# A change to a kernel

A Trainium2 kernel in raw Bass. Each change is traced through the code before it is run; then its result is given, and at the end why.

## The inputs

From the reference program:

~~~python
kernel_name = 'mk_vit_tower_cls_d1_tok_img1024_r4_10d520'
~~~

The reference program's inputs, by name, type and shape:

~~~text
x: float32 [64, 96, 96, 3]
cls_tok: float32 [1, 1, 256]
L0_tok_W_proj: float32 [256, 768]
L0_tok_b_proj: float32 [256]
L0_tok_pos_emb: float32 [36, 256]
L0_attn_Wq: float32 [4, 256, 256]
L0_attn_bq: float32 [4, 256]
L0_attn_Wk: float32 [4, 256, 256]
L0_attn_bk: float32 [4, 256]
L0_attn_Wv: float32 [4, 256, 256]
L0_attn_bv: float32 [4, 256]
L0_attn_Wo: float32 [4, 256, 256]
L0_attn_bo: float32 [4, 256]
L0_attn_ln1_s: float32 [4, 256]
L0_attn_ln1_b: float32 [4, 256]
L0_attn_W1: float32 [4, 256, 1024]
L0_attn_b1: float32 [4, 1024]
L0_attn_W2: float32 [4, 1024, 256]
L0_attn_b2: float32 [4, 256]
L0_attn_ln2_s: float32 [4, 256]
L0_attn_ln2_b: float32 [4, 256]
L0_ffn_weight: float32 [256, 256]
L0_ffn_bias: float32 [256]
~~~

## The kernel

This version passes the check below. Parts that the changes do not touch are left out, as marked.

~~~python
from contextlib import ExitStack
import concourse.bass as bass
import concourse.mybir as mybir
F32 = mybir.dt.float32
F16 = mybir.dt.float16
BF16 = mybir.dt.bfloat16
ALU = mybir.AluOpType
ACT = mybir.ActivationFunctionType
AX = mybir.AxisListType
R_MAX = bass.bass_isa.ReduceOp.max
P = 128
IMAGES = 64
GRID = 6
PATCHES = GRID * GRID
SEQ = PATCHES + 1
D = 256
DC = D // P
FF = 1024
FC = FF // P
PATCH_DIM = 16 * 16 * 3
KC = PATCH_DIM // P
LAYERS = 4
TILES = 5
TILE_IMAGES = 13
COLS = TILE_IMAGES * SEQ
PCOLS = TILE_IMAGES * PATCHES
ITEMS = LAYERS * TILES
FIRST_IMAGE = [min(t * TILE_IMAGES, IMAGES - TILE_IMAGES) for t in range(TILES)]
HALF = KC // 2
W_SCALE = 64.0
W_OFF = {"q": 0, "k": 512, "v": 1024, "o": 1536, "1": 2048, "2": 4096}
W_OUT = {"q": D, "k": D, "v": D, "o": D, "1": FF, "2": D}
W_COLS = 6144
CHUNK = 1024
BLOCK_CHUNKS = W_COLS // CHUNK
PROJ_COLS = KC * D
V_OFF = {"bq": 0, "bk": 2, "bv": 4, "bo": 6, "b2": 8, "s1": 10, "t1": 12, "s2": 14, "t2": 16, "b1": 18}
V_COLS = 26
C_PROJ, C_POS, C_CLS, C_FFN = 0, DC, DC + DC * PATCHES, 2 * DC + DC * PATCHES
C_COLS = 3 * DC + DC * PATCHES
EPS_IN = 1e-5
EPS_BLOCK = 1e-6
EPS_Z = 1e-6
ROUND = 12582912.0
LOOP_FROM, LOOP_TO = 4, 19
FIRST_STEP, LAST_STEP = -2, ITEMS + 1
FIRST_CHUNKS = {-2: (0,), -1: (1,), 0: (2, 3), 1: (4, 5), 2: (6, 7), 3: (8,)}
EXP_SET = "natural_log_exp_and_others"
GELU_SET = "gelu_apprx_tanh_and_others"
class Item:
    def __init__(self, base, layer0, kk):
        self.base, self.kk = base, kk
        self.tile = kk % TILES
        self.layer = layer0 + kk // TILES
        self.live = 0 <= kk < ITEMS
        self.last_block = kk >= ITEMS - TILES
    def count(self, per_item=1, part=None):
        return self.base * per_item + (self.kk * per_item + (per_item if part is None else part))
class Step:
    def __init__(self, k, base=0, layer0=0):
        self.k, self.base, self.layer0 = k, base, layer0
        self.embeds = k + 2 if k + 2 < TILES else None
        self.norms = k + 1 if 0 <= k + 1 < TILES else None
        self.splits = k + 3 if k + 3 < TILES else None
    def chunks(self, urgent=None):
        if urgent is not None and urgent != (self.k == LOOP_FROM + TILES - 1):
            return ()
        if self.k < LOOP_FROM:
            return FIRST_CHUNKS[self.k]
        return (self.base + (self.k + 5),) if self.k < LOOP_TO else ()
    def item(self, behind):
        return Item(self.base, self.layer0, self.k - behind)
    def final(self, behind):
        it = self.item(behind)
        return it.tile if it.live and it.last_block and self.k >= LOOP_TO else None
def run_steps(engine, step, last=LAST_STEP):
    for k in range(FIRST_STEP, LOOP_FROM):
        step(Step(k))
    with engine.Fori(0, (LOOP_TO - LOOP_FROM) // TILES) as layer:
        for k in range(LOOP_FROM, LOOP_FROM + TILES):
            step(Step(k, layer * TILES, layer))
    for k in range(LOOP_TO, last + 1):
        step(Step(k))
def vit_tower(nc, patches, w_proj, w_blocks, w_ffn, vectors, constants, out):
    ctx = ExitStack()
    with ctx:
        def sbuf(name, shape, dtype=F32):
            return ctx.enter_context(nc.sbuf_tensor(name, shape, dtype))
        def sem(name):
            return ctx.enter_context(nc.semaphore(name))
        h_spill = nc.dram_tensor("h_spill", [P, TILES, DC * COLS], F32, kind="Internal").ap()
# ... lines 92 to 102 left out
        m_hi = sbuf("m_hi", [P, DC, COLS], F16)
        m_lo = sbuf("m_lo", [P, DC, COLS], F16)
        m_sum = sbuf("m_sum", [P, DC, COLS])
        g_hi = sbuf("g_hi", [P, FC, COLS], F16)
        g_lo = sbuf("g_lo", [P, FC, COLS], F16)
# ... lines 108 to 117 left out
        stat_hi = [sbuf(f"stat_hi{i}", [P, COLS], F16) for i in (1, 2)]
        stat_lo = [sbuf(f"stat_lo{i}", [P, COLS], F16) for i in (1, 2)]
        small = sbuf("small", [P, 16])
        emb_sq = sbuf("emb_sq", [P, DC, COLS])
        def region(layer, start, shape, dtype=F32):
            n = 1
            for s in shape:
                n *= s
            wide = 2 if dtype == F32 else 1
            at = layer * 2 * W_COLS + 2 * start
            ap = weights[:, at:at + n * wide].bitcast(dtype)
            names = "abc"[:len(shape)]
            if len(shape) == 1:
                return ap
            spec = " ".join(names)
            return ap.rearrange(f"p ({spec}) -> p {spec}", **dict(zip(names[:-1], shape)))
# ... lines 134 to 146 left out
        f_hi = region(0, wide + COLS, (COLS,), F16)
        f_lo = region(0, wide + 2 * COLS, (COLS,), F16)
# ... lines 149 to 152 left out
        banks = [ctx.enter_context(nc.psum_tensor(f"bank{i}", [P, 512], F32)) for i in range(8)]
        ring = [b[:, 0:COLS] for b in banks[0:4]]
        v_bank = [b[:, 0:COLS] for b in banks[4:6]]
        mean_bank, var_bank = banks[6][:, 0:COLS], banks[7][:, 0:COLS]
# ... lines 157 to 160 left out
        w_hi_done, w_lo_done = sem("w_hi_done"), sem("w_lo_done")
# ... lines 162 to 171 left out
        fin = {s: sem("fin_" + s) for s in ("h2", "sum", "hi", "lo", "mean", "yc", "sq", "sum2", "hi2", "lo2", "var", "ln", "r", "z", "bias")}
        x_hi_done, x_lo_done = sem("x_hi_done"), sem("x_lo_done")
        q_mm, k_mm, v_mm = sem("q_mm"), sem("k_mm"), sem("v_mm")
        q_out, k_out = sem("q_out"), sem("k_out")
# ... lines 176 to 183 left out
        n1 = {s: sem("n1_" + s) for s in ("half", "y", "sum", "hi", "lo", "mean", "yc", "sq", "sum2", "hi2", "lo2", "var", "ln", "r", "t")}
        n2 = {s: sem("n2_" + s) for s in ("y", "sum", "hi", "lo", "mean", "yc", "sq", "sum2", "hi2", "lo2", "var", "ln", "r", "t")}
        m_hi_done, m_lo_done, m_sum_done = sem("m_hi_done"), sem("m_lo_done"), sem("m_sum_done")
        g_mm, g_full_done, g_hi_done, g_lo_done = sem("g_mm"), sem("g_full_done"), sem("g_hi_done"), sem("g_lo_done")
        f_mm, f_gelu = sem("f_mm"), sem("f_gelu")
# ... lines 189 to 193 left out
        prev, last_item = Item(0, 0, ITEMS - 2), Item(0, 0, ITEMS - 1)
        def need(engine, s, item, per_item=1, part=None):
            engine.wait_ge(s, item.count(per_item, part))
        def vcol(item, name, chunk):
            return vec[:, bass.ds(item.layer * V_COLS + (V_OFF[name] + chunk), 1)]
        def by_image(ap):
            return ap.rearrange("p c (i s) -> p c i s", s=SEQ)
        def per_image(sums):
            return sums[:, :, :].unsqueeze(3).to_broadcast([P, DC, TILE_IMAGES, SEQ])
        def both(stat_ap):
            return stat_ap.unsqueeze(1).to_broadcast([P, DC, COLS])
        FIRST_STAGED = 2 + sum(len(c) for c in FIRST_CHUNKS.values())
        def staged(m, step_load=False):
            if step_load or m >= FIRST_STAGED:
                return stage_w[:, 1, :], ld_w_step, (m - (FIRST_STAGED - 1)) * 16
            cols = PROJ_COLS // 2 if m < 2 else CHUNK
            return stage_w[:, m % 2, 0:cols], ld_w[m % 2], 16 * (m // 2 + 1)
        def split_places(m, in_loop):
            if not in_loop and m < 2:
                at = m * PROJ_COLS // 2
                return proj_hl[:, at:at + PROJ_COLS // 2], proj_hl[:, PROJ_COLS + at:PROJ_COLS + at + PROJ_COLS // 2]
            at = (m - 2) * (2 * CHUNK)
            return weights[:, bass.ds(at, CHUNK)], weights[:, bass.ds(at + CHUNK, CHUNK)]
        block = ctx.enter_context(nc.Block())
        @block.sync
        def _(sp):
            def load_weights(m, in_loop=False):
                dst, landed, _ = staged(0 if in_loop else m, in_loop)
                if in_loop or m >= FIRST_STAGED:
                    sp.wait_ge(w_lo_done, m)
                    sp.wait_ge(w_hi_done, m)
                elif m >= 2:
                    sp.wait_ge(w_lo_done, m - 1)
                    sp.wait_ge(w_hi_done, m - 1)
                if not in_loop and m < 2:
# ... lines 229 to 232 left out
            def load_patches(t, half):
                at = FIRST_IMAGE[t] * PATCHES
                if t > 0:
                    sp.wait_ge(img_lo_done[half], t)
                    sp.wait_ge(img_hi_done, 2 * (t - 1) + half + 1)
                ks = slice(half * HALF, (half + 1) * HALF)
                sp.dma_start(img[:, ks, :], patches[:, ks, at:at + PCOLS]).then_inc(ld_img[half], 16)
# ... lines 240 to 261 left out
            run_steps(sp, step, LOOP_TO - 1)
            sp.wait_ge(w_lo_done, 2 + LAYERS * BLOCK_CHUNKS)
            sp.wait_ge(w_hi_done, 2 + LAYERS * BLOCK_CHUNKS)
            sp.dma_start(stage_w[:, 1, 0:DC * D], w_ffn).then_inc(ld_w_step, 16)
            sp.wait_ge(spilled[0], 16 * ((TILES + 1) // 2))
            sp.wait_ge(spilled[1], 16 * (TILES // 2))
            sp.wait_ge(f_mm, 2 * 2 * TILES)
            sp.dma_start(h_in, h_spill.rearrange("p t (c n) -> p t c n", c=DC)).then_inc(h_back, 16)
            for t in range(TILES):
# ... lines 271 to 276 left out
        def _(pe):
            mm = nc.tensor.matmul
            def three_passes(dst, w_hi, w_lo, a_hi, a_lo, first, last):
                mm(dst, w_hi, a_hi, start=first, stop=False)
                mm(dst, w_hi, a_lo, start=False, stop=False)
                return mm(dst, w_lo, a_hi, start=False, stop=last)
            def project(dst, item, name, chunk, a_hi, a_lo, rows, part=None):
                for r in part or range(rows):
                    chunk_at, col = divmod(W_OFF[name] + r * W_OUT[name] + chunk * P, CHUNK)
                    at = 2 * CHUNK * chunk_at + col
                    w_hi = weights[:, bass.ds(item.layer * (2 * W_COLS) + at, P)]
                    w_lo = weights[:, bass.ds(item.layer * (2 * W_COLS) + (at + CHUNK), P)]
                    done = three_passes(dst, w_hi, w_lo, a_hi[:, r, :], a_lo[:, r, :], r == 0, r == rows - 1)
                return done
            def mean(dst, hi, lo):
                mm(dst, mean_w[:, :], hi, start=True, stop=False)
                return mm(dst, mean_w[:, :], lo, start=False, stop=True)
            def free(*holders):
                for item, s, per_item, part in holders:
                    if item.live:
                        need(pe, s, item, per_item, part)
                        return
            def project_patches(t, half, i1):
                pe.wait_ge(img_lo_done[half], t + 1)
                pe.wait_ge(img_hi_done, 2 * t + half + 1)
                if t == 0:
                    pe.wait_ge(w_lo_done, half + 1)
                if t > 0 and half == 0:
                    pe.wait_ge(embedded, t)
# ... lines 306 to 314 left out
            def step(st):
# ... lines 316 to 321 left out
                if st.norms is not None:
# ... lines 323 to 326 left out
                    elif u > 0:
                        pe.wait_ge(tok["yc"], u)
                    mean(mean_bank, emb_hi, emb_lo).then_inc(tok["mean"], 1)
                if st.embeds is not None:
                    project_patches(st.embeds, 1, i1)
                def first_mean():
                    need(pe, n1["lo"], i2)
                    if i4.live:
                        need(pe, n2["yc"], i4)
                    else:
                        pe.wait_ge(tok["yc"], st.norms + 1)
                    mean(mean_bank, stat_hi[0][:, :], stat_lo[0][:, :]).then_inc(n1["mean"], 1)
                def second_variance():
                    need(pe, n2["lo2"], i4)
                    if fin_before is not None:
                        pe.wait_ge(fin["ln"], fin_before + 1)
                    else:
                        need(pe, n1["ln"], i3)
                    mean(var_bank, stat_hi[1][:, :].bitcast(BF16), stat_lo[1][:, :]).then_inc(n2["var"], 1)
                qk = (("q", q_mm, q_out, i4, f_gelu), ("k", k_mm, k_out, i2, o_gelu))
                for j, (name, s, read, before, gelu) in enumerate(qk):
                    if i0.live:
                        a_hi, a_lo = x_hi[:, i0.tile], x_lo[:, i0.tile]
                        if j == 0:
                            need(pe, x_hi_done, i0, 2)
                            need(pe, x_lo_done, i0, 2)
                            if st.k > LOOP_FROM:
                                pe.wait_ge(w_lo_done, st.base + (st.k + 7))
                            elif st.k == 0:
                                pe.wait_ge(w_lo_done, 2 + 2)
                        for c in range(DC):
                            free((i3, g_hi_done, FC, 5 + 2 * j + c), (before, gelu, 2, c + 1), (i1, read, 2, c + 1))
                            project(ring[2 * j + c], i0, name, c, a_hi, a_lo, DC).then_inc(s, 1)
                    if j == 0 and st.norms is not None:
                        pe.wait_ge(tok["lo2"], st.norms + 1)
                        if i3.live:
                            need(pe, n1["ln"], i3)
                        elif st.norms > 0:
                            pe.wait_ge(tok["ln"], st.norms)
                        mean(var_bank, emb_hi.bitcast(BF16), emb_lo).then_inc(tok["var"], 1)
                    if j == 0 and i2.live:
                        first_mean()
                    if j == 1 and i4.live:
                        second_variance()
                if i0.live:
                    if st.embeds is not None:
                        pe.wait_ge(embedded, st.embeds + 1)
                    elif i1.live:
                        need(pe, kv_done, i1, 2)
                    for c in range(DC):
                        project(v_bank[c], i0, "v", c, a_hi, a_lo, DC).then_inc(v_mm, 1)
                if i3.live:
                    need(pe, g_lo_done, i3, 4)
                    need(pe, g_hi_done, i3, FC)
                    free((i0, q_out, 2, 1), (i3, g_hi_done, FC, 5))
                    project(ring[0], i3, "2", 0, g_hi, g_lo, FC, range(FC // 2))
                    if st.k == LOOP_FROM - 1:
                        pe.wait_ge(w_lo_done, 2 + BLOCK_CHUNKS)
                if i2.live:
                    need(pe, n1["lo2"], i2)
                    if i4.live:
                        need(pe, n2["ln"], i4)
                    else:
                        pe.wait_ge(tok["ln"], st.norms + 1)
                    mean(var_bank, stat_hi[0][:, :].bitcast(BF16), stat_lo[0][:, :]).then_inc(n1["var"], 1)
                if i3.live:
                    for c in st.chunks(urgent=True):
                        pe.wait_ge(w_lo_done, c + 3)
                    project(ring[0], i3, "2", 0, g_hi, g_lo, FC, range(FC // 2, FC)).then_inc(f_mm, 1)
                def w2_second_chunk():
                    free((i0, q_out, 2, 2), (i3, g_hi_done, FC, 6))
                    project(ring[1], i3, "2", 1, g_hi, g_lo, FC).then_inc(f_mm, 1)
                def output_projection():
                    need(pe, v_lo_done, i1)
                    for c in range(DC):
                        free((i0, k_out, 2, c + 1), (i3, g_hi_done, FC, 7 + c))
                        project(ring[2 + c], i1, "o", c, v_hi, v_lo, DC).then_inc(o_mm, 1)
                if i1.live and st.k >= ITEMS:
                    output_projection()
# ... lines 406 to 409 left out
                if i2.live:
                    need(pe, m_lo_done, i2, 2)
                    if st.k == 2:
                        pe.wait_ge(w_lo_done, 2 + 4)
                for j in range(FC):
                    if i2.live:
# ... lines 416 to 419 left out
                        else:
                            need(pe, g_hi_done, i2, FC, j - 3)
                        project(ring[j % 4], i2, "1", j, m_hi, m_lo, DC).then_inc(g_mm, 1)
                    if j == 1 and fin_tile is not None:
                        pe.wait_ge(fin["lo"], fin_tile + 1)
                        need(pe, n1["yc"], i2)
                        mean(mean_bank, f_hi, f_lo).then_inc(fin["mean"], 1)
                    if j == 3 and i3.live:
                        need(pe, n2["lo"], i3)
                        if fin_tile is not None:
                            pe.wait_ge(fin["yc"], fin_tile + 1)
                        else:
                            need(pe, n1["yc"], i2)
                        mean(mean_bank, stat_hi[1][:, :], stat_lo[1][:, :]).then_inc(n2["mean"], 1)
                if fin_tile is not None:
                    pe.wait_ge(fin["lo2"], fin_tile + 1)
                    need(pe, n1["ln"], i2)
                    mean(var_bank, f_hi.bitcast(BF16), f_lo).then_inc(fin["var"], 1)
            run_steps(pe, step)
            need(pe, n2["lo2"], prev)
            pe.wait_ge(fin["ln"], TILES - 2)
            mean(var_bank, stat_hi[1][:, :].bitcast(BF16), stat_lo[1][:, :]).then_inc(n2["var"], 1)
            need(pe, g_lo_done, last_item, 4)
            need(pe, g_hi_done, last_item, FC)
            project(ring[0], last_item, "2", 0, g_hi, g_lo, FC).then_inc(f_mm, 1)
            pe.wait_ge(ffn_rows, 1)
            need(pe, kv_done, last_item, 2)
            mm(banks[4][:, 0:1], ones32[:, :], small[:, 0:1], start=True, stop=True).then_inc(ffn_mean, 1)
            pe.wait_ge(fin["lo"], TILES - 1)
            need(pe, n2["yc"], prev)
            mean(mean_bank, f_hi, f_lo).then_inc(fin["mean"], 1)
            project(ring[1], last_item, "2", 1, g_hi, g_lo, FC).then_inc(f_mm, 1)
            pe.wait_ge(fin["lo2"], TILES - 1)
            need(pe, n2["ln"], prev)
            mean(var_bank, f_hi.bitcast(BF16), f_lo).then_inc(fin["var"], 1)
            need(pe, n2["lo"], last_item)
            pe.wait_ge(fin["yc"], TILES - 1)
            mean(mean_bank, stat_hi[1][:, :], stat_lo[1][:, :]).then_inc(n2["mean"], 1)
            need(pe, n2["lo2"], last_item)
            pe.wait_ge(fin["ln"], TILES - 1)
            mean(var_bank, stat_hi[1][:, :].bitcast(BF16), stat_lo[1][:, :]).then_inc(n2["var"], 1)
            pe.wait_ge(fin["lo"], TILES)
            need(pe, n2["yc"], last_item)
            mean(mean_bank, f_hi, f_lo).then_inc(fin["mean"], 1)
            pe.wait_ge(fin["lo2"], TILES)
            need(pe, n2["ln"], last_item)
            mean(var_bank, f_hi.bitcast(BF16), f_lo).then_inc(fin["var"], 1)
            pe.wait_ge(ffn_done, 2)
            for t in range(TILES):
# ... lines 469 to 480 left out
        def _(act):
            run = nc.scalar.activation
            def split_hi(m, in_loop=False):
                src, landed, value = staged(m, in_loop)
                act.wait_ge(landed, value)
                run(split_places(m, in_loop)[0], src, ACT.Copy, scale=W_SCALE).then_inc(w_hi_done, 1)
            def split_patches_hi(t, half):
                if t == 0:
                    split_hi(half)
                act.wait_ge(ld_img[half], 16 * (t + 1))
                if t > 0:
                    act.wait_ge(tok_mm, 2 * (t - 1) + half + 1)
                ks = slice(half * HALF, (half + 1) * HALF)
                run(img_hi[:, ks, :], img[:, ks, :], ACT.Copy).then_inc(img_hi_done, 1)
            def final_rstd(t):
                act.wait_ge(fin["var"], t + 1)
                run(f_stat, var_bank, ACT.Ln, bias=small[:, 14:15]).then_inc(fin["ln"], 1)
                act.wait_ge(fin["ln"], t + 1)
                run(f_stat, f_stat, ACT.Exp, scale=-0.5).then_inc(fin["r"], 1)
            def final_square(t):
                act.wait_ge(fin["yc"], t + 1)
                if t > 0:
                    act.wait_ge(fin["sum2"], t)
                run(f_sq, z[:, t], ACT.Square).then_inc(fin["sq"], 1)
                run(h_out[:, t, 0], h_out[:, t, 0], ACT.Identity, bias=const[:, C_FFN:C_FFN + 1]).then_inc(fin["bias"], 1)
            def second_rstd(item):
                need(act, n2["var"], item)
                run(stat[1][:, :], var_bank, ACT.Ln, bias=small[:, 15:16]).then_inc(n2["ln"], 1)
                need(act, n2["ln"], item)
                run(stat[1][:, :], stat[1][:, :], ACT.Exp, scale=-0.5).then_inc(n2["r"], 1)
            def step(st):
# ... lines 512 to 514 left out
                    nc.scalar.preload_act_table_set(EXP_SET)
                if st.k == FIRST_STEP:
                    for half in range(2):
                        split_patches_hi(0, half)
                if fin_before is not None:
                    final_rstd(fin_before)
                if st.k == LOOP_FROM:
                    for parity in range(2):
                        act.wait_ge(spilled[parity], 16 * ((TILES + 1 - parity) // 2))
                for c in st.chunks(urgent=True):
                    split_hi(c + 2, in_loop=True)
                if i1.live:
                    need(act, den_done, i1)
                    run(den, den, ACT.Ln, bias=small[:, 15:16]).then_inc(den_ln, 1)
                    need(act, den_ln, i1)
                    run(den, den, ACT.Exp, scale=-1.0).then_inc(rz_done, 1)
                def value_hi():
                    need(act, v_done, i1)
                    if i2.live:
                        need(act, o_mm, i2, 2)
                    run(v_hi[:, :, :], den, ACT.Copy).then_inc(v_hi_done, 1)
# ... lines 536 to 547 left out
                for name, chan, s, dst, done, prior in (("bq", 0, q_mm, q_e, q_out, q_done), ("bk", 2, k_mm, k_e, k_out, kvsum_done)):
                    if i0.live:
                        if i1.live:
                            need(act, prior, i1)
                        for c in range(DC):
                            need(act, s, i0, 2, c + 1)
                            run(dst[:, c], ring[chan + c], ACT.Identity, bias=vcol(i0, name, c),
                                scale=1 / W_SCALE).then_inc(done, 1)
                    if chan == 0 and i2.live:
                        need(act, n1["yc"], i2)
                        run(branch[0][:, :, :], y[0][:, :, :], ACT.Square).then_inc(n1["sq"], 1)
                if st.norms is not None:
                    act.wait_ge(tok["var"], u + 1)
                    run(emb_stat[u % 2], var_bank, ACT.Ln, bias=small[:, 14:15]).then_inc(tok["ln"], 1)
                    act.wait_ge(tok["ln"], u + 1)
                    run(emb_stat[u % 2], emb_stat[u % 2], ACT.Exp, scale=-0.5).then_inc(tok["r"], 1)
                    act.wait_ge(tok["t"], u + 1)
                    for c in range(DC):
                        run(x_hi[:, u, c], emb_c[:, c], ACT.Copy).then_inc(x_hi_done, 1)
                if i4.live:
                    second_rstd(i4)
# ... lines 569 to 575 left out
                if i4.live and fin_tile is None:
                    for c in range(DC):
                        need(act, n2["t"], i4, 2, c + 1)
                        run(x_hi[:, i4.tile, c], y[1][:, c], ACT.Identity, bias=vcol(i4, "t2", c)).then_inc(x_hi_done, 1)
                if i2.live:
                    need(act, n1["var"], i2)
                    run(stat[0][:, :], var_bank, ACT.Ln, bias=small[:, 15:16]).then_inc(n1["ln"], 1)
                    need(act, n1["ln"], i2)
                    run(stat[0][:, :], stat[0][:, :], ACT.Exp, scale=-0.5).then_inc(n1["r"], 1)
# ... lines 585 to 589 left out
                if i2.live:
                    for c in range(DC):
                        need(act, n1["t"], i2, 2, c + 1)
                        run(m_hi[:, c], y[0][:, c], ACT.Identity, bias=vcol(i2, "t1", c)).then_inc(m_hi_done, 1)
                if i1.live:
                    nc.scalar.preload_act_table_set(GELU_SET)
                def w2_gelu():
                    if i4.live:
                        need(act, n2["sum2"], i4)
                    for c in range(DC):
                        need(act, f_mm, i3, 2, c + 1)
                        run(branch[1][:, c], ring[c], ACT.Gelu_apprx_tanh, bias=vcol(i3, "b2", c),
                            scale=1 / W_SCALE).then_inc(f_gelu, 1)
                def output_gelus():
                    if i2.live:
                        need(act, n1["sum2"], i2)
                    for c in range(DC):
                        need(act, o_mm, i1, 2, c + 1)
                        run(branch[0][:, c], ring[2 + c], ACT.Gelu_apprx_tanh, bias=vcol(i1, "bo", c),
                            scale=1 / W_SCALE).then_inc(o_gelu, 1)
                    need(act, o_gelu, i1, 2)
                    run(branch[0][:, :, :], branch[0][:, :, :], ACT.Gelu_apprx_tanh).then_inc(o_gelu2, 1)
# ... lines 612 to 663 left out
        def _(dve):
            tt, ts, stt = nc.vector.tensor_tensor, nc.vector.tensor_scalar, nc.vector.scalar_tensor_tensor
            def split_lo(m, in_loop=False):
                src, landed, value = staged(m, in_loop)
                hi, lo = split_places(m, in_loop)
                dve.wait_ge(w_hi_done, m + 1)
                dve.wait_ge(landed, value)
                stt(out=lo, in0=src, scalar=W_SCALE, in1=hi, op0=ALU.mult, op1=ALU.subtract).then_inc(w_lo_done, 1)
            def split(src, hi, lo, s_hi, s_lo, value):
                nc.vector.tensor_copy(hi, src).then_inc(s_hi, 1)
                dve.wait_ge(s_hi, value)
                tt(lo, src, hi, ALU.subtract).then_inc(s_lo, 1)
# ... lines 676 to 680 left out
            def add_bias_to_positions():
                dve.wait_ge(ld_const, 32)
                for c in range(DC):
                    src = const[:, C_POS + c * PATCHES:C_POS + (c + 1) * PATCHES]
                    ts(pos[:, c], src, const[:, C_PROJ + c:C_PROJ + c + 1], None, ALU.add).then_inc(pos_done, 1)
                for layer in range(LAYERS):
                    at = layer * V_COLS + V_OFF["bv"]
                    ts(vec64[:, layer * DC:(layer + 1) * DC], vec[:, at:at + DC], W_SCALE, None,
                       ALU.mult).then_inc(pos_done, 1)
            def split_patches_lo(t):
                dve.wait_ge(img_hi_done, 2 * t + 1)
                dve.wait_ge(ld_img[0], 16 * (t + 1))
                tt(img_lo[:, 0:HALF, :], img[:, 0:HALF, :], img_hi[:, 0:HALF, :], ALU.subtract).then_inc(img_lo_done[0], 1)
            def embed(t):
# ... lines 695 to 706 left out
                last.then_inc(embedded, 1)
            def scaled(item, which, n):
                for c in range(DC):
                    stt(out=y[which][:, c], in0=y[which][:, c], scalar=vcol(item, ("s1", "s2")[which], c),
                        in1=stat[which][:, :], op0=ALU.mult, op1=ALU.mult).then_inc(n["t"], 1)
            def shifted_lo(item, which, hi, lo, hi_done, hi_count, lo_done):
                for c in range(DC):
                    dve.wait_ge(hi_done, hi_count(c))
                    stt(out=lo[:, c], in0=y[which][:, c], scalar=vcol(item, ("t1", "t2")[which], c),
                        in1=hi[:, c], op0=ALU.add, op1=ALU.subtract).then_inc(lo_done, 1)
            def final_split(t):
                dve.wait_ge(fin["sum"], t + 1)
                split(f_stat, f_hi, f_lo, fin["hi"], fin["lo"], t + 1)
            def final_centre(t):
                dve.wait_ge(fin["mean"], t + 1)
                tt(z[:, t], h_out[:, t], both(mean_bank), ALU.subtract).then_inc(fin["yc"], 1)
            def final_split2(t):
                dve.wait_ge(fin["sum2"], t + 1)
                split(f_stat, f_hi.bitcast(BF16), f_lo, fin["hi2"], fin["lo2"], t + 1)
            def final_scale(t):
                dve.wait_ge(fin["r"], t + 1)
                tt(z[:, t], z[:, t], both(f_stat), ALU.mult).then_inc(fin["z"], 1)
            def final_max(t):
                dve.wait_ge(fin["z"], t + 1)
                nc.vector.tensor_reduce(small[:, 1 + t:2 + t], z[:, t], AX.XY, ALU.max,
                                        apply_absolute_value=True).then_inc(zmax_done, 1)
            def attention_residual(item):
                dve.wait_ge(h_back, 16)
                for c in range(DC):
                    need(dve, n2["t"], item, 2, c + 1)
                    stt(out=h_out[:, item.tile, c], in0=y[1][:, c], scalar=vcol(item, "t2", c),
                        in1=h_in[:, item.tile, c], op0=ALU.add, op1=ALU.add).then_inc(fin["h2"], 1)
            def step(st):
                i0, i1, i2, i3, i4 = (st.item(b) for b in range(5))
# ... lines 741 to 746 left out
                if st.norms is not None:
                    u = st.norms
                    if u > 0:
                        dve.wait_ge(x_lo_done, 2 * u)
                    dve.wait_ge(tok["mean"], u + 1)
                    tt(emb_c, emb_y[u % 2], both(mean_bank), ALU.subtract).then_inc(tok["yc"], 1)
                def values():
                    need(dve, num_done, i1)
                    need(dve, rz_done, i1)
                    stt(out=den, in0=q_r, scalar=1 / W_SCALE, in1=den, op0=ALU.mult, op1=ALU.mult).then_inc(v_done, 1)
                def value_lo():
                    need(dve, v_hi_done, i1)
                    need(dve, v_done, i1)
                    tt(v_lo[:, :, :], den, v_hi[:, :, :], ALU.subtract).then_inc(v_lo_done, 1)
# ... lines 761 to 770 left out
                    embed(st.embeds)
                if i2.live:
                    need(dve, n1["mean"], i2)
                    tt(y[0][:, :, :], y[0][:, :, :], both(mean_bank), ALU.subtract).then_inc(n1["yc"], 1)
                if i1.live and st.k >= LOOP_FROM:
                    values()
                if st.k == LOOP_FROM:
                    for parity in range(2):
                        dve.wait_ge(spilled[parity], 16 * ((TILES + 1 - parity) // 2))
                for c in st.chunks(urgent=True):
                    split_lo(c + 2, in_loop=True)
                def positive_and_negative(e, r, out_s, pos_s, neg_s):
                    need(dve, out_s, i0, 2)
                    ts(r, e, 0.0, 1.0, ALU.max, ALU.add).then_inc(pos_s, 1)
                    ts(e, e, 0.0, None, ALU.min).then_inc(neg_s, 1)
                if i0.live:
                    if i1.live:
                        need(dve, v_done, i1)
                    positive_and_negative(q_e, q_r, q_out, q_pos, q_neg)
                if i2.live:
                    need(dve, n1["sum2"], i2)
                    split(stat[0][:, :], stat_hi[0][:, :].bitcast(BF16), stat_lo[0][:, :], n1["hi2"], n1["lo2"], i2.count())
                if i1.live and st.k >= ITEMS:
                    value_lo()
                if i0.live:
                    positive_and_negative(k_e, k_r, k_out, k_pos, k_neg)
                if st.norms is not None:
                    dve.wait_ge(tok["r"], u + 1)
                    tt(emb_c, emb_c, both(emb_stat[u % 2]), ALU.mult).then_inc(tok["t"], 1)
                if st.embeds is not None:
                    t = st.embeds
                    dve.wait_ge(tok["sum"], t + 1)
# ... lines 803 to 810 left out
                if i0.live:
                    for e, r, pos_s, exp_s, done in ((q_e, q_r, q_pos, q_exp, q_done), (k_e, k_r, k_pos, k_exp, k_done)):
                        need(dve, exp_s, i0)
                        need(dve, pos_s, i0)
                        stt(out=r, in0=e, scalar=-1.0, in1=r, op0=ALU.add, op1=ALU.add).then_inc(done, 1)
                if i1.live and LOOP_FROM <= st.k < ITEMS:
                    value_lo()
                if i4.live and fin_tile is None:
                    ahead = Item(i4.base, i4.layer, i4.kk + TILES)
                    shifted_lo(i4, 1, x_hi[:, i4.tile], x_lo[:, i4.tile], x_hi_done, lambda c: ahead.count(2, c + 1), x_lo_done)
                if i2.live:
                    need(dve, n1["r"], i2)
                    scaled(i2, 0, n1)
                if i0.live:
                    need(dve, k_done, i0)
                    nc.vector.tensor_reduce(k_sum[:, :, :], by_image(k_r), AX.X, ALU.add).then_inc(ksum_done, 1)
                    for c in range(DC):
                        need(dve, v_mm, i0, 2, c + 1)
                        stt(out=k_e[:, c], in0=v_bank[c], scalar=vec64[:, bass.ds(i0.layer * DC + c, 1)],
                            in1=k_r[:, c], op0=ALU.add, op1=ALU.mult).then_inc(kv_done, 1)
                if fin_tile is not None:
                    attention_residual(i4)
                if i2.live:
                    shifted_lo(i2, 0, m_hi, m_lo, m_hi_done, lambda c: i2.count(2, c + 1), m_lo_done)
                if i0.live:
                    need(dve, kv_done, i0, 2)
                    nc.vector.tensor_reduce(kv_sum[:, :, :], by_image(k_e), AX.X, ALU.add).then_inc(kvsum_done, 1)
                    need(dve, ksum_done, i0)
                    need(dve, q_done, i0)
                    tt(by_image(den), by_image(q_r), per_image(k_sum), ALU.mult).then_inc(den_done, 1)
                for c in st.chunks(urgent=False):
                    split_lo(c + 2, st.k >= LOOP_FROM)
                if fin_before is not None:
# ... lines 844 to 847 left out
                if i3.live:
                    need(dve, n2["sum"], i3)
                    split(stat[1][:, :], stat_hi[1][:, :], stat_lo[1][:, :], n2["hi"], n2["lo"], i3.count())
                def g_low(pair):
                    need(dve, g_hi_done, i2, FC, 2 * pair + 2)
                    tt(g_lo[:, 2 * pair:2 * pair + 2], g_full[:, pair % 2], g_hi[:, 2 * pair:2 * pair + 2],
                       ALU.subtract).then_inc(g_lo_done, 1)
                if i2.live:
                    g_low(0)
# ... lines 857 to 859 left out
                    g_low(1)
                if i3.live:
                    need(dve, n2["mean"], i3)
                    tt(y[1][:, :, :], y[1][:, :, :], both(mean_bank), ALU.subtract).then_inc(n2["yc"], 1)
                if i2.live:
                    g_low(2)
                if i1.live:
                    need(dve, n1["sum"], i1)
                    split(stat[0][:, :], stat_hi[0][:, :], stat_lo[0][:, :], n1["hi"], n1["lo"], i1.count())
                if fin_tile is not None:
                    final_split2(fin_tile)
                if i2.live:
                    g_low(3)
                if i3.live:
                    need(dve, n2["sum2"], i3)
                    split(stat[1][:, :], stat_hi[1][:, :].bitcast(BF16), stat_lo[1][:, :], n2["hi2"], n2["lo2"], i3.count())
            run_steps(dve, step)
            w32 = stage_w[:, 1, 0:DC * D]
            dve.wait_ge(ld_w_step, 16 * (LOOP_TO - LOOP_FROM + 1))
            nc.vector.tensor_reduce(small[:, 0:1], w32, AX.X, ALU.add, apply_absolute_value=True).then_inc(ffn_rows, 1)
            final_scale(TILES - 3)
            final_max(TILES - 3)
# ... lines 882 to 884 left out
            def final_sum(t):
                dve.wait_ge(fin["h2"], 2 * (t + 1))
                dve.wait_ge(fin["z"], t)
                tt(f_stat, h_out[:, t, 0], h_out[:, t, 1], ALU.add).then_inc(fin["sum"], 1)
            def final_sum2(t):
                dve.wait_ge(fin["sq"], t + 1)
                tt(f_stat, f_sq[:, 0], f_sq[:, 1], ALU.add).then_inc(fin["sum2"], 1)
            final_sum(TILES - 2)
            final_split(TILES - 2)
# ... lines 894 to 909 left out
            dve.wait_ge(fin["h2"], 2 * (TILES - 1))
            tt(y[1][:, :, :], m_sum[:, :, :], branch[1][:, :, :], ALU.add).then_inc(n2["y"], 1)
            need(dve, n2["y"], last_item)
            tt(stat[1][:, :], y[1][:, 0], y[1][:, 1], ALU.add).then_inc(n2["sum"], 1)
            need(dve, n2["sum"], last_item)
            split(stat[1][:, :], stat_hi[1][:, :], stat_lo[1][:, :], n2["hi"], n2["lo"], last_item.count())
# ... lines 916 to 918 left out
            need(dve, n2["sq"], last_item)
            tt(stat[1][:, :], branch[1][:, 0], branch[1][:, 1], ALU.add).then_inc(n2["sum2"], 1)
            need(dve, n2["sum2"], last_item)
            split(stat[1][:, :], stat_hi[1][:, :].bitcast(BF16), stat_lo[1][:, :], n2["hi2"], n2["lo2"], last_item.count())
# ... lines 923 to 940 left out
            for t in range(TILES):
                dve.wait_ge(z_round, t + 1)
                ts(z[:, t], z[:, t], ROUND - 128.0, ROUND + 127.0, ALU.max, ALU.min).then_inc(z_clip, 1)
                dve.wait_ge(z_clip, t + 1)
                ts(z_int[:, t], z[:, t], -ROUND, None, ALU.add).then_inc(z_int_done, 1)
            for t in range(TILES):
                dve.wait_ge(y_mm, 2 * t + 1)
                dve.wait_ge(fin["bias"], t + 1)
                stt(out=h_out[:, t, 0], in0=banks[2 * (t % 2)][:, 0:COLS], scalar=small[:, 7:8],
                    in1=h_out[:, t, 0], op0=ALU.mult, op1=ALU.add).then_inc(y_first, 1)
        @block.gpsimd
        def _(pool):
            tt = nc.gpsimd.tensor_tensor
            def split_patches_lo(t):
                pool.wait_ge(img_hi_done, 2 * t + 2)
                pool.wait_ge(ld_img[1], 16 * (t + 1))
                tt(img_lo[:, HALF:KC, :], img[:, HALF:KC, :], img_hi[:, HALF:KC, :], ALU.subtract).then_inc(img_lo_done[1], 1)
            def step(st):
# ... lines 959 to 962 left out
                if st.norms is not None:
                    u = st.norms
                    pool.wait_ge(tok["sq"], u + 1)
                    tt(emb_stat[u % 2], emb_sq[:, 0], emb_sq[:, 1], ALU.add).then_inc(tok["sum2"], 1)
                if st.embeds is not None:
                    t = st.embeds
                    pool.wait_ge(embedded, t + 1)
                    tt(emb_stat[t % 2], emb_y[t % 2][:, 0], emb_y[t % 2][:, 1], ALU.add).then_inc(tok["sum"], 1)
                if st.splits is not None:
                    split_patches_lo(st.splits)
                if i2.live:
                    need(pool, n1["sq"], i2)
                    tt(stat[0][:, :], branch[0][:, 0], branch[0][:, 1], ALU.add).then_inc(n1["sum2"], 1)
                if fin_tile is not None:
                    pool.wait_ge(fin["h2"], 2 * (fin_tile + 1))
                    if fin_before is not None:
                        pool.wait_ge(fin["z"], fin_before + 1)
                    tt(f_stat, h_out[:, fin_tile, 0], h_out[:, fin_tile, 1], ALU.add).then_inc(fin["sum"], 1)
                if i3.live:
                    need(pool, f_gelu, i3, 2)
                    need(pool, m_sum_done, i3)
                    if i4.live and fin_tile is None:
                        ahead = Item(i4.base, i4.layer, i4.kk + TILES)
                        need(pool, x_lo_done, ahead, 2)
                    elif fin_tile is not None:
                        pool.wait_ge(fin["h2"], 2 * (fin_tile + 1))
                    tt(y[1][:, :, :], m_sum[:, :, :], branch[1][:, :, :], ALU.add).then_inc(n2["y"], 1)
                    need(pool, n2["y"], i3)
                    tt(stat[1][:, :], y[1][:, 0], y[1][:, 1], ALU.add).then_inc(n2["sum"], 1)
                if i2.live:
                    need(pool, m_lo_done, i2, 2)
                    tt(m_sum[:, :, :], m_hi[:, :, :], m_lo[:, :, :], ALU.add).then_inc(m_sum_done, 1)
                if i0.live:
                    need(pool, kvsum_done, i0)
                    need(pool, den_done, i0)
                    tt(by_image(q_r), by_image(q_r), per_image(kv_sum), ALU.mult).then_inc(num_done, 1)
                if i1.live:
                    need(pool, o_gelu2, i1)
                    if i2.live:
                        need(pool, m_lo_done, i2, 2)
                    tt(y[0][:, :, :], branch[0][:, :, :], x_hi[:, i1.tile], ALU.add).then_inc(n1["half"], 1)
                    need(pool, n1["half"], i1)
                    tt(y[0][:, :, :], y[0][:, :, :], x_lo[:, i1.tile], ALU.add).then_inc(n1["y"], 1)
                    need(pool, n1["y"], i1)
                    tt(stat[0][:, :], y[0][:, 0], y[0][:, 1], ALU.add).then_inc(n1["sum"], 1)
                if fin_tile is not None:
                    pool.wait_ge(fin["sq"], fin_tile + 1)
                    tt(f_stat, f_sq[:, 0], f_sq[:, 1], ALU.add).then_inc(fin["sum2"], 1)
                if i3.live:
                    need(pool, n2["sq"], i3)
                    tt(stat[1][:, :], branch[1][:, 0], branch[1][:, 1], ALU.add).then_inc(n2["sum2"], 1)
            run_steps(pool, step)
            pool.wait_ge(zmax_done, TILES + 1)
            nc.gpsimd.partition_all_reduce(small[:, 12:13], small[:, 11:12], P, R_MAX).then_inc(zall_done, 1)
            for t in range(TILES):
                pool.wait_ge(y_scaled, t + 1)
                tt(h_out[:, t, 1], h_out[:, t, 1], z[:, t, 1], ALU.add).then_inc(y_second, 1)
def kernel(**inputs):
    import numpy as np
    import concourse.bacc as bacc
    from concourse.bass_utils import run_bass_kernel_spmd
    def get(name):
        return np.asarray(inputs[name])
    def rows(a, cols):
        return a.reshape(-1, P, cols).transpose(1, 0, 2).reshape(P, -1)
# ... lines 1028 to 1043 left out
    args = [nc.dram_tensor(n, a.shape, F32, kind="ExternalInput").ap() for n, a in arrays.items()]
    out = nc.dram_tensor("out", (P, DC, IMAGES * SEQ), F32, kind="ExternalOutput").ap()
# ... lines 1046 to 1049 left out
~~~

## The check

Each version is built for the chip and then run in the instruction-level simulator with its race detector on. The run must end, and the outputs must be finite and agree with the reference within bounds. A version can fail by a data race, a semaphore race, a deadlock, NaN or inf, wrong values, a read of memory that it has not written, or a refusal by the build. The simulator fills memory that was never written with NaN and refuses most reads of bytes that still belong to an earlier tile.

## Change 1, to the kernel above

~~~diff
--- before.py
+++ after.py
@@ -291,6 +291,21 @@
             def mean(dst, hi, lo):
                 mm(dst, mean_w[:, :], hi, start=True, stop=False)
                 return mm(dst, mean_w[:, :], lo, start=False, stop=True)
+            def variance2(item):
+                need(pe, n2["lo2"], item)
+                mean(var_bank, stat_hi[1][:, :].bitcast(BF16), stat_lo[1][:, :]).then_inc(n2["var"], 1)
+            def final_variance(t):
+                pe.wait_ge(fin["lo2"], t + 1)
+                need(pe, n1["ln"], Item(0, 0, t + ITEMS - TILES + 2))
+                mean(var_bank, f_hi.bitcast(BF16), f_lo).then_inc(fin["var"], 1)
+            def w2_first_chunk(item, between):
+                need(pe, g_lo_done, item, 4)
+                need(pe, g_hi_done, item, FC)
+                for r in range(FC):
+                    for other in between.get(r, ()):
+                        other()
+                    done = project(ring[0], item, "2", 0, g_hi, g_lo, FC, range(r, r + 1))
+                done.then_inc(f_mm, 1)
             def free(*holders):
                 for item, s, per_item, part in holders:
                     if item.live:
@@ -337,12 +352,11 @@
                         pe.wait_ge(tok["yc"], st.norms + 1)
                     mean(mean_bank, stat_hi[0][:, :], stat_lo[0][:, :]).then_inc(n1["mean"], 1)
                 def second_variance():
-                    need(pe, n2["lo2"], i4)
                     if fin_before is not None:
                         pe.wait_ge(fin["ln"], fin_before + 1)
                     else:
                         need(pe, n1["ln"], i3)
-                    mean(var_bank, stat_hi[1][:, :].bitcast(BF16), stat_lo[1][:, :]).then_inc(n2["var"], 1)
+                    variance2(i4)
                 qk = (("q", q_mm, q_out, i4, f_gelu), ("k", k_mm, k_out, i2, o_gelu))
                 for j, (name, s, read, before, gelu) in enumerate(qk):
                     if i0.live:
@@ -366,7 +380,7 @@
                         mean(var_bank, emb_hi.bitcast(BF16), emb_lo).then_inc(tok["var"], 1)
                     if j == 0 and i2.live:
                         first_mean()
-                    if j == 1 and i4.live:
+                    if j == 1 and i4.live and st.k <= LOOP_TO:
                         second_variance()
                 if i0.live:
                     if st.embeds is not None:
@@ -375,24 +389,26 @@
                         need(pe, kv_done, i1, 2)
                     for c in range(DC):
                         project(v_bank[c], i0, "v", c, a_hi, a_lo, DC).then_inc(v_mm, 1)
-                if i3.live:
-                    need(pe, g_lo_done, i3, 4)
-                    need(pe, g_hi_done, i3, FC)
-                    free((i0, q_out, 2, 1), (i3, g_hi_done, FC, 5))
-                    project(ring[0], i3, "2", 0, g_hi, g_lo, FC, range(FC // 2))
-                    if st.k == LOOP_FROM - 1:
-                        pe.wait_ge(w_lo_done, 2 + BLOCK_CHUNKS)
-                if i2.live:
+                def first_variance():
                     need(pe, n1["lo2"], i2)
                     if i4.live:
                         need(pe, n2["ln"], i4)
                     else:
                         pe.wait_ge(tok["ln"], st.norms + 1)
                     mean(var_bank, stat_hi[0][:, :].bitcast(BF16), stat_lo[0][:, :]).then_inc(n1["var"], 1)
-                if i3.live:
+                def w2_last_weights():
                     for c in st.chunks(urgent=True):
                         pe.wait_ge(w_lo_done, c + 3)
-                    project(ring[0], i3, "2", 0, g_hi, g_lo, FC, range(FC // 2, FC)).then_inc(f_mm, 1)
+                if i3.live:
+                    if st.k == LOOP_FROM - 1:
+                        pe.wait_ge(w_lo_done, 2 + BLOCK_CHUNKS)
+                    between = {4: (first_variance, w2_last_weights)}
+                    if fin_before is not None:
+                        between = {2: (lambda: final_variance(fin_before),), 4: (second_variance,), 6: (first_variance,)}
+                    free((i0, q_out, 2, 1), (i3, g_hi_done, FC, 5))
+                    w2_first_chunk(i3, between)
+                elif i2.live:
+                    first_variance()
                 def w2_second_chunk():
                     free((i0, q_out, 2, 2), (i3, g_hi_done, FC, 6))
                     project(ring[1], i3, "2", 1, g_hi, g_lo, FC).then_inc(f_mm, 1)
@@ -431,17 +447,11 @@
                         else:
                             need(pe, n1["yc"], i2)
                         mean(mean_bank, stat_hi[1][:, :], stat_lo[1][:, :]).then_inc(n2["mean"], 1)
-                if fin_tile is not None:
-                    pe.wait_ge(fin["lo2"], fin_tile + 1)
-                    need(pe, n1["ln"], i2)
-                    mean(var_bank, f_hi.bitcast(BF16), f_lo).then_inc(fin["var"], 1)
             run_steps(pe, step)
-            need(pe, n2["lo2"], prev)
-            pe.wait_ge(fin["ln"], TILES - 2)
-            mean(var_bank, stat_hi[1][:, :].bitcast(BF16), stat_lo[1][:, :]).then_inc(n2["var"], 1)
-            need(pe, g_lo_done, last_item, 4)
-            need(pe, g_hi_done, last_item, FC)
-            project(ring[0], last_item, "2", 0, g_hi, g_lo, FC).then_inc(f_mm, 1)
+            def second_variance():
+                pe.wait_ge(fin["ln"], TILES - 2)
+                variance2(prev)
+            w2_first_chunk(last_item, {2: (lambda: final_variance(TILES - 3),), 4: (second_variance,)})
             pe.wait_ge(ffn_rows, 1)
             need(pe, kv_done, last_item, 2)
             mm(banks[4][:, 0:1], ones32[:, :], small[:, 0:1], start=True, stop=True).then_inc(ffn_mean, 1)
@@ -521,8 +531,6 @@
                 if st.k == LOOP_FROM:
                     for parity in range(2):
                         act.wait_ge(spilled[parity], 16 * ((TILES + 1 - parity) // 2))
-                for c in st.chunks(urgent=True):
-                    split_hi(c + 2, in_loop=True)
                 if i1.live:
                     need(act, den_done, i1)
                     run(den, den, ACT.Ln, bias=small[:, 15:16]).then_inc(den_ln, 1)
@@ -556,6 +564,8 @@
                     if chan == 0 and i2.live:
                         need(act, n1["yc"], i2)
                         run(branch[0][:, :, :], y[0][:, :, :], ACT.Square).then_inc(n1["sq"], 1)
+                    for c in st.chunks(urgent=True) if chan == 0 else ():
+                        split_hi(c + 2, in_loop=True)
                 if st.norms is not None:
                     act.wait_ge(tok["var"], u + 1)
                     run(emb_stat[u % 2], var_bank, ACT.Ln, bias=small[:, 14:15]).then_inc(tok["ln"], 1)
@@ -777,8 +787,6 @@
                 if st.k == LOOP_FROM:
                     for parity in range(2):
                         dve.wait_ge(spilled[parity], 16 * ((TILES + 1 - parity) // 2))
-                for c in st.chunks(urgent=True):
-                    split_lo(c + 2, in_loop=True)
                 def positive_and_negative(e, r, out_s, pos_s, neg_s):
                     need(dve, out_s, i0, 2)
                     ts(r, e, 0.0, 1.0, ALU.max, ALU.add).then_inc(pos_s, 1)
@@ -790,6 +798,8 @@
                 if i2.live:
                     need(dve, n1["sum2"], i2)
                     split(stat[0][:, :], stat_hi[0][:, :].bitcast(BF16), stat_lo[0][:, :], n1["hi2"], n1["lo2"], i2.count())
+                for c in st.chunks(urgent=True):
+                    split_lo(c + 2, in_loop=True)
                 if i1.live and st.k >= ITEMS:
                     value_lo()
                 if i0.live:
@@ -824,14 +834,13 @@
                 if i0.live:
                     need(dve, k_done, i0)
                     nc.vector.tensor_reduce(k_sum[:, :, :], by_image(k_r), AX.X, ALU.add).then_inc(ksum_done, 1)
+                if i2.live:
+                    shifted_lo(i2, 0, m_hi, m_lo, m_hi_done, lambda c: i2.count(2, c + 1), m_lo_done)
+                if i0.live:
                     for c in range(DC):
                         need(dve, v_mm, i0, 2, c + 1)
                         stt(out=k_e[:, c], in0=v_bank[c], scalar=vec64[:, bass.ds(i0.layer * DC + c, 1)],
                             in1=k_r[:, c], op0=ALU.add, op1=ALU.mult).then_inc(kv_done, 1)
-                if fin_tile is not None:
-                    attention_residual(i4)
-                if i2.live:
-                    shifted_lo(i2, 0, m_hi, m_lo, m_hi_done, lambda c: i2.count(2, c + 1), m_lo_done)
                 if i0.live:
                     need(dve, kv_done, i0, 2)
                     nc.vector.tensor_reduce(kv_sum[:, :, :], by_image(k_e), AX.X, ALU.add).then_inc(kvsum_done, 1)
@@ -866,10 +875,10 @@
                 if i1.live:
                     need(dve, n1["sum"], i1)
                     split(stat[0][:, :], stat_hi[0][:, :], stat_lo[0][:, :], n1["hi"], n1["lo"], i1.count())
+                if i2.live:
+                    g_low(3)
                 if fin_tile is not None:
                     final_split2(fin_tile)
-                if i2.live:
-                    g_low(3)
                 if i3.live:
                     need(dve, n2["sum2"], i3)
                     split(stat[1][:, :], stat_hi[1][:, :].bitcast(BF16), stat_lo[1][:, :], n2["hi2"], n2["lo2"], i3.count())
@@ -989,9 +998,6 @@
                     tt(y[1][:, :, :], m_sum[:, :, :], branch[1][:, :, :], ALU.add).then_inc(n2["y"], 1)
                     need(pool, n2["y"], i3)
                     tt(stat[1][:, :], y[1][:, 0], y[1][:, 1], ALU.add).then_inc(n2["sum"], 1)
-                if i2.live:
-                    need(pool, m_lo_done, i2, 2)
-                    tt(m_sum[:, :, :], m_hi[:, :, :], m_lo[:, :, :], ALU.add).then_inc(m_sum_done, 1)
                 if i0.live:
                     need(pool, kvsum_done, i0)
                     need(pool, den_done, i0)
@@ -1011,6 +1017,9 @@
                 if i3.live:
                     need(pool, n2["sq"], i3)
                     tt(stat[1][:, :], branch[1][:, 0], branch[1][:, 1], ALU.add).then_inc(n2["sum2"], 1)
+                if i2.live:
+                    need(pool, m_lo_done, i2, 2)
+                    tt(m_sum[:, :, :], m_hi[:, :, :], m_lo[:, :, :], ALU.add).then_inc(m_sum_done, 1)
             run_steps(pool, step)
             pool.wait_ge(zmax_done, TILES + 1)
             nc.gpsimd.partition_all_reduce(small[:, 12:13], small[:, 11:12], P, R_MAX).then_inc(zall_done, 1)
~~~

### Trace

**1. Hunks in order.**
- PE helpers `variance2`, `final_variance`, `w2_first_chunk`: `var_bank`, `ring[0]`, `n2["lo2"]`, `fin["lo2"]`, `n1["ln"]`, `f_mm`.
- PE `second_variance` goes through `variance2`; its early call is limited to `st.k <= LOOP_TO`.
- PE W2 first chunk is issued row by row, with variance matmuls between rows.
- PE `fin["var"]` matmul leaves the end of the step; the tail is rewritten.
- ACT urgent `split_hi` moves behind the q evacuation and the n1 square.
- DVE urgent `split_lo` moves behind the n1 `hi2`/`lo2` split.
- DVE `shifted_lo(i2, ...)` moves ahead of the `kv_done` products; the two lines calling `attention_residual(i4)` disappear.
- DVE `g_low(3)` and `final_split2` swap.
- Pool `m_sum` add moves to the end of the step.

**2. W2 rows and urgent weights.** Do rows 4..7 run before their weights arrive? Row r of "2" sits at column 4096 + 256r, so rows 0..3 are chunk 4 and rows 4..7 chunk 5 of the layer. The urgent step is k = 8 of the loop body. In its last trip `base` is 10, c = 10 + 13 = 23, layer 3 chunk 5, wanted by item 15. `between = {4: (first_variance, w2_last_weights)}` places the wait `w_lo_done >= 26` before row 4. At k = 3 the wait for 8 now precedes row 0; chunk 5 is split at k = 1, so it can be met. `project` passes `r == 0` as start and `r == rows - 1` as stop with rows = 8, so single-row calls still make one accumulation group. The variance matmuls between rows go to `var_bank`, bank 7, while `ring[0]` is bank 0. The Trainium skill's PSUM page gives a zero region as one 2 KiB bank times the written quadrants, so a start in bank 7 leaves bank 0's bits alone.

**3. Urgent split moved on ACT and DVE.** Can the two wait for each other? ACT now does `q_out`, then the square after `n1["yc"]`, then `split_hi`. DVE issues `n1["yc"]` early, then handles q after `q_out`, then waits `n1["sum2"]`, which Pool makes from `n1["sq"]`; only then does it wait `w_hi_done`. Each awaited item precedes the split on its producer. PE's q waits `w_lo_done >= base + k + 7`, which is 15 at base 0, k = 8; the split of this step has m = 15 and raises the count to 16, so q needs only earlier splits. `first_variance` needs `n1["lo2"]`, which DVE issues ahead of `split_lo`. No cycle appears in the printed lines.

**4. `shifted_lo` ahead of `kv_done`.** It waits `m_hi_done`, which ACT raises after `n1["t"]`. DVE issues `scaled(i2, 0, n1)` before this place, and its input `n1["r"]` follows `n1["var"]` from PE. PE issues `v_mm` earlier than that variance, and the v projection waits `kv_done` of i1, a previous step's value. The later `kv_done` of i0 is therefore not part of a loop here.

**5. Pool's `m_sum` moved.** Pool's y[1] add for i3 reads `m_sum` after `need(pool, m_sum_done, i3)`. At k = 4 that is item 1, whose sum was produced at the end of step 3. The overwrite for item 2 comes at the end of step 4, after `need(pool, n2["y"], i3)`, so the reader has finished. Is the next `m_hi` write ordered after this read of `m_hi`? In step k+1 Pool issues `n1["sum2"]` behind the `m_sum` add. From there the path is DVE `lo2`, PE `n1["var"]`, ACT `n1["r"]`, DVE `n1["t"]`, ACT `m_hi`. The Trainium skill warns that Pool's cores may run apart, but core k serves the same 16 partitions in both instructions, and completion of the second needs every core past its share of the first.

**6. `final_variance` deferred.** ACT begins a step with `final_rstd(fin_before)`, waiting `fin["var"]`. The binding of `fin_before` is left out; its uses fit the tile one step behind `fin_tile`, so k = 20 gives 0. PE at k = 20 has i0 dead, so it issues `first_mean` (needing values of step 19), then rows 0 and 1, then `final_variance(0)`, needing `n1["ln"]` of item 0 + 20 - 5 + 2 = 17, made in step 19. Neither waits on ACT's step 20. In the tail, t = 2 asks for item 19, handled at k = 21. This rearrangement is consistent, provided `fin["lo2"]` arrives.

**7. The removed residual.** Who produces `fin["h2"]` now? The increment is in `attention_residual`: `in1=h_in[:, item.tile, c], op0=ALU.add, op1=ALU.add).then_inc(fin["h2"], 1)`, two per tile. It also fills `h_out[:, item.tile, c]`. In the step the printed call was

`if fin_tile is not None:` / `attention_residual(i4)`

Both lines have a minus sign, and no plus line anywhere in the diff calls it. The definition survives without a printed caller.

The steps needing it: `final(4)` requires k >= 19 and an item in 15..19. k = 19 gives item 15, tile 0; k = 20 gives tile 1; k = 21 gives tile 2, the last step. The tail starts with `final_sum(TILES - 2)`, tile 3, so the removed call served tiles 0, 1 and 2.

Waits left behind: Pool has `pool.wait_ge(fin["h2"], 2 * (fin_tile + 1))`, i.e. 2, 4, 6, and a second copy ahead of the y[1] add. DVE's tail has `dve.wait_ge(fin["h2"], 2 * (t + 1))`, 8 for t = 3.

**8. Can a left-out line supply it?** Parts of DVE's step are left out, and those are unchanged by the diff. With the printed call, one visit per tile gives exactly the 2 per tile that every wait counts. A second, hidden call for tiles 0..2 would have doubled the counts and loosened those waits in the passing version; nothing printed suggests one. Any calls in the left-out tail lie behind the stepped program on DVE.

**9. Following k = 19.** `fin["h2"]` is 0. Pool passes `n1["sum2"]` and stops at `fin["h2"] >= 2`. It therefore never issues `fin["sum"]` for tile 0, `n2["y"]` for item 16, or `num_done` for item 19. DVE's printed `need(dve, n2["sum"], i3)`, item 16, cannot be met, so DVE never reaches any tail call. PE stops at `pe.wait_ge(fin["lo"], 1)` or earlier, and ACT waits on them. The stop does not depend on timing.

**10. Remaining places.** Swapping `g_low(3)` with `final_split2` only places a `g_hi_done` wait earlier; `g_mm` for j = 6, 7 does wait behind `fin["mean"]` at j = 1 and `n2["mean"]` at j = 3 on PE, whose inputs are earlier DVE instructions. No second fault emerges.

**11. Weighing.** The reordered matmuls, splits and `m_sum` hold up in the printed lines. The lost `attention_residual(i4)` leaves Pool's wait at step 19 without a producer on every schedule, before any output is stored. The missing `h_out` data would matter only afterwards, since its readers lie behind the same wait. The forecast is a run that stops with the engines waiting for ever.

Verdict before the run: it deadlocks (chance of passing: 3 in 100).

### Result

The version deadlocked.

~~~text
DeadlockException: Deadlock detected!
simulate(): machine quiescent with 18 timeline(s) still parked — deadlock:
  core 0 I-12920: parked on SemWait { wait: SyncWait { sync_type: semaphore, id: 207, ant_name: Some("g_mm"), wait_mode: sem_ge_imm, wait_value: Some(139), wait_reg: None }, receive_overhead_ns: 4 }
  core 0 I-15376: parked on SemWait { wait: SyncWait { sync_type: semaphore, id: 133, ant_name: Some("fin_sum"), wait_mode: sem_ge_imm, wait_value: Some(1), wait_reg: None }, receive_overhead_ns: 7 }
  core 0 I-16147: parked on SemWait { wait: SyncWait { sync_type: semaphore, id: 132, ant_name: Some("fin_h2"), wait_mode: sem_ge_imm, wait_value: Some(2), wait_reg: None }, receive_overhead_ns: 35 }
[cut]
~~~

## Trying a fix

Steps 7 and 9 found it: Pool parks at `fin_h2` >= 2 for tile 0, DVE at `fin_sum` >= 1 in `final_split(0)`. The `g_mm` wait for 139 is item 17, j = 2, downstream. The rest is cut. The lost call belongs after the `kv_done` products.

~~~diff
--- before.py
+++ after.py
@@ -842,4 +842,6 @@
                         stt(out=k_e[:, c], in0=v_bank[c], scalar=vec64[:, bass.ds(i0.layer * DC + c, 1)],
                             in1=k_r[:, c], op0=ALU.add, op1=ALU.mult).then_inc(kv_done, 1)
+                if fin_tile is not None:
+                    attention_residual(i4)
                 if i0.live:
                     need(dve, kv_done, i0, 2)
~~~

The call restores two `fin["h2"]` increments for each of tiles 0, 1 and 2, so Pool's waits for 2, 4 and 6 can be met. It keeps its place between the `kv_done` products and `kv_sum`, while `shifted_lo` stays early. `n2["t"]` likely comes from an earlier left-out DVE line. The deferred `final_variance` and late `m_sum` are exercised in the last steps and tail for the first time, so a hidden second fault is the main risk. Chance of passing: 88 in 100.

The patched version passed the check.

The pass confirms that the restored call feeds the waits at tiles 0, 1 and 2 and that no second fault stops the simulated run; no chip was used. It cures the fault: the counts and the `h_out` data both return, and nothing of the change's reordering is given up. Behind the `den_done` product would be another place, untested. That `final_split(0)` is where DVE parks, and where `n2["t"]` is made, were guesses at left-out lines. The late `m_sum` add was new only in the last steps: Pool had already run it in each step from k = 2 until it stopped at k = 19. The moved hunks were not tested singly.

## Why change 1 failed

The rule comes from the code: a `wait_ge` needs an increment that can still be reached. Before the change, the call of `attention_residual(i4)` ahead of `shifted_lo` supplied two increments of `fin["h2"]` for each of tiles 0, 1 and 2, and Pool's waits depended on them.

A chip would hang too: the Trainium skill's page on debugging hangs names unsatisfiable semaphore waits as a usual cause.

The trace in hindsight. The forecast of a deadlock was right, and by the real cause. Step 7 decided it by finding the call removed with none added; step 9 followed it to Pool's wait at k = 19.

One side remark is false. Step 7: "The tail starts with `final_sum(TILES - 2)`". DVE's tail starts with the `tensor_reduce` of `w32`, then `final_scale(TILES - 3)` and `final_max(TILES - 3)`. The conclusion about tiles 0, 1 and 2 stands.

Step 6 guessed the unseen binding of `fin_before`, and step 8 argued that no left-out line supplies the call. The deadlock and the two-line repair settle step 8. The patched version leaves the moved splits, the `m_sum` add and the interleaved variances in place, so its pass supports steps 2 to 6 and 10, in the simulator only.

To carry over. When a reordering diff deletes a helper call beside lines that it moves, find the matching added call; if there is none, list the semaphores that the helper raises, the waits that still need its increments, and the buffers that only it fills.
